# A change to a kernel

A Trainium2 kernel in raw Bass for eight cores. Each change is traced through the code before it is run; then its result is given, and at the end why.

## The inputs

From the reference program:

~~~python
kernel_name = 'mk_sandwich_d1_jaxref_1024_9f56c7'
def setup_inputs(seed: int = 0):
    np.random.seed(seed)
    _w = jnp.asarray
    def _L0_attn_setup():
        import jax, jax.numpy as jnp
        import numpy as np
        EPS = 1e-06
        def _phi(x):
            return jax.nn.elu(x) + 1.0
        key = jax.random.key(seed)
        k1, k2, k3, k4, k5 = jax.random.split(key, 5)
        B, S, H, Dh = (4, 4096, 16, 64)
        E = H * Dh
        query = jax.random.normal(k1, (B, S, E), dtype=jnp.float32)
        scale = 1.0 / np.sqrt(Dh)
        Wq = jax.random.normal(k2, (H, Dh, Dh), dtype=jnp.float32) * scale
        Wk = jax.random.normal(k3, (H, Dh, Dh), dtype=jnp.float32) * scale
        Wv = jax.random.normal(k4, (H, Dh, Dh), dtype=jnp.float32) * scale
        Wo = jax.random.normal(k5, (E, E), dtype=jnp.float32) * (1.0 / np.sqrt(E))
        return {'query': query, 'Wq': Wq, 'Wk': Wk, 'Wv': Wv, 'Wo': Wo}
    _L0_attn_in = _L0_attn_setup()
    def _L0_ffn_setup():
        import jax, jax.numpy as jnp
        import numpy as np
        D_MODEL = 1024
        key = jax.random.key(seed)
        k_x, k_w, k_a1, k_a2 = jax.random.split(key, 4)
        x = jax.random.normal(k_x, (4, 2048, D_MODEL), dtype=jnp.float32)
        weight = jax.random.normal(k_w, (D_MODEL, D_MODEL), dtype=jnp.float32) * 0.02
        aux_weight1 = jax.random.normal(k_a1, (D_MODEL, D_MODEL), dtype=jnp.float32) * 0.02
        aux_weight2 = jax.random.normal(k_a2, (D_MODEL, D_MODEL), dtype=jnp.float32) * 0.02
        bias = jnp.zeros((D_MODEL,), dtype=jnp.float32)
        return {'x': x, 'weight': weight, 'aux_weight1': aux_weight1, 'aux_weight2': aux_weight2, 'bias': bias}
    _L0_ffn_in = _L0_ffn_setup()
    _d = {
        "L0_attn_query": _L0_attn_in["query"],
        "L0_attn_Wq": _L0_attn_in["Wq"],
        "L0_attn_Wk": _L0_attn_in["Wk"],
        "L0_attn_Wv": _L0_attn_in["Wv"],
        "L0_attn_Wo": _L0_attn_in["Wo"],
        "L0_ffn_weight": _L0_ffn_in["weight"],
        "L0_ffn_aux_weight1": _L0_ffn_in["aux_weight1"],
        "L0_ffn_aux_weight2": _L0_ffn_in["aux_weight2"],
        "L0_ffn_bias": _L0_ffn_in["bias"],
    }
    _x0 = _d["L0_attn_query"]
    _d["L0_attn_query"] = jax.random.normal(jax.random.fold_in(jax.random.key(seed), 1), (16, 2048, 1024), dtype=_x0.dtype)
    del _x0
    return _d
~~~

## The kernel

This version passes the check below. Parts that the changes do not touch are left out, as marked.

~~~python
import numpy as np
import concourse.bass as bass
import concourse.mybir as mybir
from concourse.bass_utils import run_bass_kernel_spmd
from contextlib import ExitStack
F32 = mybir.dt.float32
BF16 = mybir.dt.bfloat16
AF = mybir.ActivationFunctionType
ALU = mybir.AluOpType
D = 1024
NCH = 8
NCORES = 8
SEQ_PER_CORE = 2
SEQLEN = 2048
NT = SEQLEN // 128
NG = SEQ_PER_CORE * NT
ROWS = SEQ_PER_CORE * SEQLEN
# ... lines 18 to 20 left out
B0 = 24
SLOTS = B0 + NG + 3
FIRST_Q = 8
FIRST_P = 16
NSTAGE = 2 * NCH
def k_tile(T):
    if 0 <= T < B0 + 4:
        return T
    return T - 2 if B0 + 6 <= T < B0 + 10 else None
def q_at(T):
    s = T - B0
# ... lines 32 to 36 left out
def den_at(T):
    s = T - B0
    if T == 17:
        return 0
    return s // 4 + 1 if s % 4 == 0 and 0 <= s <= 24 else None
def scale_at(T):
    s = T - B0
    if T in (21, 22):
        return 0, T - 21
    return (s // 4 + 1, s % 4 - 2) if 0 <= s < 28 and s % 4 >= 2 else None
def kv_at(T):
    s = T - B0
    if T < B0:
# ... lines 50 to 52 left out
def b_tile(T):
    return T - B0 if B0 <= T < B0 + NG else None
def b_tiles(T):
    s = T - B0
    if s == NG - 2:
        return [NG - 2, NG - 1]
    return [s] if 0 <= s < NG - 2 else []
def build_nc():
# ... lines 61 to 65 left out
    wo_d = nc.dram_tensor("wo", [D, D], F32, kind="ExternalInput").ap()
    wt_d = nc.dram_tensor("wt", [D, D], F32, kind="ExternalInput").ap()
# ... lines 68 to 71 left out
    y_d = nc.dram_tensor("y", [ROWS, D], F32, kind="ExternalOutput").ap()
    rden_d = nc.dram_tensor("rden_scratch", [NG // 4, 16, 512], BF16).ap()
    A = nc.alloc_sbuf_tensor
# ... lines 75 to 78 left out
    eye_b = A("eye_b", [128, 128], BF16)
# ... lines 80 to 90 left out
    x1_b = [late[:, i * D:(i + 1) * D] for i in range(5)]
    t_b = [late[:, (5 + i) * D:(6 + i) * D] for i in range(2)]
    xn2_b = [big_aq[:, (14 + i) * D:(15 + i) * D] for i in range(2)]
    xn2t_b = [A(f"xn2t_b{i}", [128, D], BF16) for i in range(2)]
    xa_b = [first.bitcast(F32)[:, i * D:(i + 1) * D] for i in range(3)]
    xn_b = [first[:, (6 + i) * D:(7 + i) * D] for i in range(2)] + [A("xn_b2", [128, D], BF16)[:]]
# ... lines 97 to 101 left out
    rdbc_b = A("rdbc_b", [128, NCH * 512], BF16)
    junk_b = A("junk_b", [128, D], BF16)
    bias_b = xb_b[(NSTAGE + 1) % 3]
# ... lines 105 to 114 left out
    nm1_s = A("nm1_s", [128, NG], F32)
    bn_s = [A(f"bn_s{i}", [128, 12], F32) for i in range(2)]
    ag_s = [A(f"ag_s{i}", [128, 2], F32) for i in range(2)]
    sw_s = [A(f"sw_s{i}", [128, 1], F32) for i in range(2)]
    nw_s = [A(f"nw_s{i}", [128, 1], F32) for i in range(2)]
    ve_s = A("ve_s", [128, 4], F32)
    r1_s = [A(f"r1_s{i}", [128, 1], F32) for i in range(2)]
    ss_s = [A(f"ss_s{i}", [128, 4], F32) for i in range(2)]
    r2_s = [A(f"r2_s{i}", [128, 1], F32) for i in range(2)]
    r3_s = [A(f"r3_s{i}", [128, 1], F32) for i in range(2)]
    mb3_s = [A(f"mb3_s{i}", [128, 1], F32) for i in range(2)]
    r4_s = [A(f"r4_s{i}", [128, 1], F32) for i in range(2)]
    mb4_s = [A(f"mb4_s{i}", [128, 1], F32) for i in range(2)]
    PS_K = nc.alloc_psum_tensor("PS_K", [128, D], F32)
    PS_G = nc.alloc_psum_tensor("PS_G", [128, D], F32)
# ... lines 130 to 143 stand in the diff
    def rows(g):
        return slice(g * 128, (g + 1) * 128)
    with ExitStack() as st:
        def sem(name):
            return st.enter_context(nc.semaphore(name))
        s_xa = [sem(f"xa_loaded{i}") for i in range(3)]
# ... lines 150 to 157 stand in the diff
        g_const = sem("pool_const")
        g_s = sem("pool_small")
        g_xn = sem("pool_xn")
        g_w = sem("pool_weight_centred")
        g_r2 = sem("pool_r2")
# ... lines 163 to 168 stand in the diff
        v_ag = sem("dve_ag")
        v_kf = sem("dve_kf")
        v_gz = sem("dve_gz")
# ... lines 172 to 181 stand in the diff
        a_rk = sem("act_relu_k")
        a_ex = sem("act_exp_k")
        a_rl = sem("act_relu_q")
        a_eq = sem("act_exp_q")
        a_gt = sem("act_gt")
        a_kvt = sem("act_kvt")
        a_kv = sem("act_kv_half")
        a_den = sem("act_den")
        a_s2 = sem("act_ss2")
        a_s3 = sem("act_ss3")
# ... lines 192 to 197 stand in the diff
        p_kvt = sem("pe_kvt")
        p_qp = sem("pe_q_piece")
        p_pp = sem("pe_p_piece")
        p_kv = sem("pe_kv_half")
        p_q = sem("pe_q")
        p_d = sem("pe_den")
        p_a = sem("pe_a")
        p_h = sem("pe_h")
        st.enter_context(nc.allow_low_precision(
            "deliberate bf16 matmul-operand casts; fp32 accumulation and elementwise math"))
        st.enter_context(nc.allow_non_contiguous_dma("broadcasts and small spreads"))
        block = st.enter_context(nc.Block())
        def xb_index(g):
            return NSTAGE + 2 + g
# ... lines 212 to 216 left out
        def _(e):
# ... lines 218 to 220 left out
            def stage(n):
                if n >= 3:
                    e.wait_ge(g_w, n - 2)
                elif n == 2:
                    e.wait_ge(v_w, 2)
                src, i = wt_d if n < NCH else wo_d, n + 1
                e.dma_start(out=xb_b[i % 3][:], in_=src[rows(n % NCH), :]).then_inc(s_xb[i % 3], 16)
            def load_bias():
                e.wait_ge(g_w, NSTAGE - 2)
                e.dma_start(out=bias_b[:], in_=bias_d.broadcast_to([128, D])
                            ).then_inc(s_xb[(NSTAGE + 1) % 3], 16)
            def load_b(g):
                n = xb_index(g)
                if g < 2:
                    e.wait_ge(g_w, NSTAGE - 1 + g)
                elif g == 2:
                    e.wait_ge(v_p, 2 * NCH)
# ... lines 238 to 257 stand in the diff
                    e.wait_ge(v_rd, b)
                e.dma_start(out=den_r[:], in_=den_s.rearrange("h (a b) -> h a b", b=64)
                            ).then_inc(s_den, 16)
            def keep(b):
# ... lines 262 to 270 stand in the diff
            for T in range(-1, SLOTS):
                s = T - B0
# ... lines 273 to 283 stand in the diff
                    load_bias()
                if T in (NSTAGE, NSTAGE + 1):
# ... lines 286 to 298 stand in the diff
        def _(e):
            n_small = [0]
            def small(inst):
                inst.then_inc(g_s, 1)
                n_small[0] += 1
            def settle():
                e.wait_ge(g_s, n_small[0])
            def load(name, dst, src):
                e.dma_start(out=dst, in_=src).then_inc(s_w[name], 16)
            def big(name, dst, src):
                load(name, dst.rearrange("p (c n) -> p c n", c=NCH),
                     src.rearrange("(c p) n -> p c n", p=128))
            def rstd(k, dst, var, scale):
                ve = ve_s[:, k:k + 1]
                small(e.tensor_scalar(ve, var, scale, float(EPS_LN), ALU.mult, ALU.add))
                settle()
                return e.tensor_tensor(dst, ve, pw_s[:], ALU.pow)
            def norm1(g):
# ... lines 317 to 319 left out
                small(e.tensor_scalar(nm1_s[:, g:g + 1], ag_s[j][:, 0:1], -1.0, 0.0,
                                      ALU.mult, ALU.add))
# ... lines 322 to 325 left out
                e.tensor_scalar(xn_b[g % 3], xa_b[g % 3], nm1_s[:, g:g + 1], r1_s[j][:],
                                ALU.add, ALU.mult).then_inc(g_xn, 1)
            def centre(n):
                j = n % 2
                e.wait_ge(a_sw, n + 1)
                small(e.tensor_scalar(nw_s[j][:], sw_s[j][:], -1.0 / D, 0.0, ALU.mult, ALU.add))
# ... lines 332 to 334 left out
                e.tensor_scalar(chunk(dst, n % NCH, D), xb_b[(n + 1) % 3][:], nw_s[j][:], 1.0,
                                ALU.add, ALU.mult).then_inc(g_w, 1)
            def rstd4(g):
                j = g % 2
                e.wait_ge(a_s4, g + 1)
                if g >= 2:
                    e.wait_ge(v_y, g - 1)
                rstd(3, r4_s[j][:], ss_s[j][:, 3:4], 1.0 / D ** 3).then_inc(g_r4, 1)
            def shift4(g):
                j = g % 2
                e.wait_ge(g_r4, g + 1)
                small(e.tensor_scalar(mb4_s[j][:], ss_s[j][:, 2:3], r4_s[j][:], -1.0 / D,
                                      ALU.mult, ALU.mult))
                settle()
                e.wait_ge(a_s3, g + 1)
# ... lines 350 to 355 stand in the diff
                if g >= 2:
                    e.wait_ge(v_x1, g - 1)
                if g:
                    e.wait_ge(g_r2, g)
                rstd(1, r2_s[j][:], ss_s[j][:, 0:1], 1.0 / D).then_inc(g_r2, 1)
            def norm3(g):
                j = g % 2
                e.wait_ge(a_s3, g + 1)
                small(rstd(2, r3_s[j][:], ss_s[j][:, 1:2], 1.0 / D))
                settle()
                small(e.tensor_scalar(mb3_s[j][:], nm1_s[:, g:g + 1], r3_s[j][:], float(ALPHA),
# ... lines 367 to 373 stand in the diff
            e.memset(ones_b[:], 1.0).then_inc(g_const, 1)
            big("a1", big_a1, a1_d)
            load("wq", wq_b[:], wq_d)
            load("wv", wv_b[:], wv_d)
            big("a2", a2_b, a2_d)
            e.wait_ge(g_const, 2)
            norm1(0)
            for T in range(SLOTS):
                s = T - B0
                if T < B0 and k_tile(T + 1) is not None:
# ... lines 384 to 394 stand in the diff
                for g in b_tiles(T)[:1]:
# ... lines 396 to 420 stand in the diff
                    i = mm(chunk(PS_K, c), xnt[:, c * SEQLEN + t * 128:c * SEQLEN + (t + 1) * 128],
                           chunk(wk_b, c), True, True)
                i.then_inc(p_k, 1)
                k_free[0] = (a_ex, g + 1)
            def gram(g):
                t = g % NT
                e.wait_ge(v_kf, g + 1)
                if g == NT:
                    e.wait_ge(v_gz, 1)
                for c in range(NCH):
                    for k in range(2):
                        hs = slice(c * 128 + 64 * k, c * 128 + 64 * (k + 1))
                        mm(PS_G[64 * k:64 * (k + 1), c * 64:(c + 1) * 64], kf_b[g % 2][:, hs],
                           xn_b[g % 3][:, hs], t == 0 and c == 0, t == NT - 1)
                for c in range(NCH):
                    i = mm(PS_G[:, 512 + c:513 + c], chunk(kf_b[g % 2], c), ones_b[:, 0:1],
                           t == 0 and c == 0, t == NT - 1)
                i.then_inc(p_g, 1)
# ... lines 439 to 445 stand in the diff
            def kv_t(seq):
                e.wait_ge(a_gt, seq + 1)
# ... lines 448 to 460 stand in the diff
                        e.wait_ge((a_kv, v_kv)[h], n)
                    mm(ps_kv[seq][:, h * 512:(h + 1) * 512], chunk(gt_b, c),
                       chunk(wo_b, c, D)[:, h * 512:(h + 1) * 512], True, True).then_inc(p_kv, 1)
            def q_half(i, h):
                if i == 0 and h == 0:
                    e.wait_ge(s_w["a1"], 16)
                    e.wait_ge(g_w, NCH)
                if i:
                    e.wait_ge(v_q, 2 * i - 1 + h)
                for k in range(NCH):
                    r = mm(PS_H[:, h * 512:(h + 1) * 512],
                           chunk(big_a1, k, D)[:, i * 128:(i + 1) * 128],
                           chunk(big_wt, k, D)[:, h * 512:(h + 1) * 512], k == 0, k == NCH - 1)
                r.then_inc(p_qp, 1)
            def p_half(i, h):
                if i == 0:
                    e.wait_ge(s_w["a2"], 16)
                    e.wait_ge(v_q, 2 * NCH)
                else:
                    e.wait_ge(v_p, 2 * i - 1 + h)
                for k in range(NCH):
                    r = mm(PS_H[:, h * 512:(h + 1) * 512],
                           chunk(q_b, k, D)[:, i * 128:(i + 1) * 128],
                           chunk(a2_b, k, D)[:, h * 512:(h + 1) * 512], k == 0, k == NCH - 1)
# ... lines 485 to 492 stand in the diff
                for c2 in range(2):
                    c = 2 * p + c2
                    r = mm(chunk(PS_K, c2, 512), chunk(wq_b, c),
                           xnt[:, c * SEQLEN + b * 512:c * SEQLEN + (b + 1) * 512], True, True)
                r.then_inc(p_q, 1)
                k_free[0] = (a_eq, i + 1)
            def den(b, s):
                e.wait_ge(v_qf, 4 * b + 4)
                e.wait_ge(v_gz, b // 4 + 1)
                if b == 0:
                    e.wait_ge(a_xt, NT)
                elif s < 3:
                    e.wait_ge(v_p, 2 * NCH)
                else:
                    e.wait_ge(a_t, s - 2)
                for c in range(NCH):
                    r = mm(ps_den(b), chunk(zblk_b, c, 16), chunk(qf_b[b % 3], c, 512),
                           c == 0, c == NCH - 1)
                r.then_inc(p_d, 1)
            def attend(g):
# ... lines 513 to 524 stand in the diff
                        r = mm(ps_att(g)[:, h * 512:(h + 1) * 512], qf_b[b % 3][:, lo:lo + 128],
# ... lines 526 to 534 stand in the diff
                        e.wait_ge(a_t, g - 1)
                    elif g == NG - 9:
# ... lines 537 to 544 stand in the diff
                           chunk(p_b, c, D)[:, h * 512:(h + 1) * 512], c == 0, c == NCH - 1)
                if h:
                    r.then_inc(p_h, 1)
            e.wait_ge(v_w, 2)
            for T in range(SLOTS):
# ... lines 550 to 558 stand in the diff
                if FIRST_Q <= T < FIRST_Q + NCH:
                    q_half(T - FIRST_Q, 0)
                if FIRST_P <= T < FIRST_P + NCH:
                    p_half(T - FIRST_P, 0)
                if T == 18 or s == 12:
# ... lines 564 to 581 stand in the diff
                    if k_tile(T) is not None:
                        k_feat(k_tile(T))
                    if last is not None:
                        gram(last)
                else:
                    if last is not None:
                        gram(last)
                    if k_tile(T) is not None:
                        k_feat(k_tile(T))
                if len(steps) > 1:
                    q_step(steps[1])
                if T == 17 or s == 11:
                    gram_t(seq)
                if T == 17:
                    den(0, s)
        @block.vector
        def _(e):
            def stats1(g):
                j = g % 2
                wait_xa(e, g)
                if g >= 2:
                    e.wait_ge(g_xn, g - 1)
                e.bn_stats(bn_s[j][:, 0:6], xa_b[g % 3][:, 0:512])
                e.bn_stats(bn_s[j][:, 6:12], xa_b[g % 3][:, 512:1024]).then_inc(v_bn, 1)
                e.wait_ge(v_bn, g + 1)
                e.bn_aggr(ag_s[j][:], bn_s[j][:]).then_inc(v_ag, 1)
            def kf(g):
                j = g % 2
                e.wait_ge(a_ex, g + 1)
# ... lines 611 to 616 stand in the diff
                dst = chunk(qf_b[i // 4 % 3], i % 4, D)
                e.scalar_tensor_tensor(dst, exq_b[i % 2][:], 1.0, dst, ALU.min, ALU.add
                                       ).then_inc(v_qf, 1)
            def gram_out(seq):
                e.wait_ge(p_g, (seq + 1) * NT)
                if seq:
                    e.wait_ge(p_gt, seq)
                    e.wait_ge(p_d, 4 * seq)
                for k in range(2):
                    e.tensor_copy(
                        bass.AP(gblk_b, 64 * k * 1025, [[1024, 64], [128, NCH], [1, 64]]),
                        bass.AP(PS_G, 64 * k * 1024, [[1024, 64], [64, NCH], [1, 64]]))
                    i = e.tensor_copy(bass.AP(zblk_b, 64 * k * 128 + k, [[128, 64], [18, NCH]]),
                                      bass.AP(PS_G, 64 * k * 1024 + 512, [[1024, 64], [1, NCH]]))
                i.then_inc(v_gz, 1)
            def q_out(i, h):
                hs = slice(h * 512, (h + 1) * 512)
                e.wait_ge(p_qp, 2 * i + h + 1)
                e.tensor_copy(chunk(q_b, i, D)[:, hs], PS_H[:, hs]).then_inc(v_q, 1)
            def p_out(i, h):
                hs = slice(h * 512, (h + 1) * 512)
                e.wait_ge(p_pp, 2 * i + h + 1)
                if i == 0:
                    wait_xb(e, NSTAGE + 1)
                e.scalar_tensor_tensor(chunk(p_b, i, D)[:, hs], bias_b[:, hs], 1.0 / (ALPHA * D),
                                       PS_H[:, hs], ALU.mult, ALU.add).then_inc(v_p, 1)
            def kv_out(seq, c):
                e.wait_ge(p_kv, 2 * (seq * NCH + c) + 2)
                e.tensor_copy(chunk(kv_b[seq], c, D)[:, 512:1024], ps_kv[seq][:, 512:1024]
                              ).then_inc(v_kv, 1)
            def recip(b):
                e.wait_ge(s_den, 16 * (b + 1))
                if b:
                    e.wait_ge(s_rden, 16 * b)
                e.reciprocal(rden_r[:], den_r[:]).then_inc(v_rd, 1)
            def scale_q(b, half):
                e.wait_ge(s_rdbc, 32 * (b + 1))
                e.wait_ge(p_d, b + 1)
                for p in (2 * half, 2 * half + 1):
                    e.tensor_tensor(chunk(qf_b[b % 3], p, D), chunk(qf_b[b % 3], p, D),
                                    chunk(rdbc_b, p, D), ALU.mult).then_inc(v_q2, 1)
            def resid(g):
                e.wait_ge(p_a, g + 1)
                wait_xb(e, xb_index(g))
                e.wait_ge(g_r2, g + 1)
                if g >= 5:
                    e.wait_ge(s_out[g % 5], 16 * (g // 5))
                e.scalar_tensor_tensor(x1_b[g % 5], ps_att(g)[:], r2_s[g % 2][:],
                                       xb_b[xb_index(g) % 3][:], ALU.mult, ALU.add
                                       ).then_inc(v_x1, 1)
            def finish(g):
                e.wait_ge(g_x1, g + 1)
# ... lines 669 to 674 stand in the diff
            e.wait_ge(s_w["eye"], 16)
            e.tensor_copy(eye_b[:], eye_f[:]).then_inc(v_w, 1)
            stats1(0)
            wait_xb(e, 0)
            e.tensor_copy(wk_b[:], xb_b[0][:]).then_inc(v_w, 1)
            e.wait_ge(v_const, 3)
            for T in range(SLOTS):
                s = T - B0
# ... lines 683 to 692 stand in the diff
                if FIRST_Q <= T < FIRST_Q + NCH:
                    q_out(T - FIRST_Q, 0)
                if FIRST_P <= T < FIRST_P + NCH:
                    p_out(T - FIRST_P, 0)
                if T < B0 and k_tile(T - 1) is not None:
                    kf(k_tile(T - 1))
                if kvs[0] is not None:
# ... lines 700 to 705 stand in the diff
                    q_out(T - FIRST_Q, 1)
                if FIRST_P <= T < FIRST_P + NCH:
# ... lines 708 to 720 stand in the diff
                if len(q_at(T)) > 1:
                    qf(q_at(T)[1])
        @block.scalar
        def _(e):
            def load_a(g):
# ... lines 726 to 740 stand in the diff
                    e.wait_ge(*last_junk[0])
                return junk_b[:]
# ... lines 743 to 750 stand in the diff
                if n >= 2:
                    e.wait_ge(g_w, n - 1)
                e.activation(junk(), xb_b[(n + 1) % 3][:], AF.Identity,
                             accum_out=sw_s[n % 2][:]).then_inc(a_sw, 1)
                last_junk[0] = (a_sw, n + 1)
            def phi_k(g):
                e.wait_ge(p_k, g + 1)
                if g >= 2:
                    e.wait_ge(p_g, g - 1)
                    e.wait_ge(v_kf, g - 1)
                e.activation(kf_b[g % 2][:], PS_K[:], AF.Relu).then_inc(a_rk, 1)
                e.activation(ex_b[g % 2][:], PS_K[:], AF.Exp).then_inc(a_ex, 1)
            def phi_q(i):
                b = i // 4
                e.wait_ge(p_q, i + 1)
                if b >= 3:
                    e.wait_ge(p_a, 4 * (b - 2))
                e.activation(chunk(qf_b[b % 3], i % 4, D), PS_K[:], AF.Relu).then_inc(a_rl, 1)
# ... lines 769 to 771 left out
            def gram_t_out(seq):
# ... lines 773 to 775 left out
                e.activation(gt_b[:], ps_gt[seq], AF.Copy).then_inc(a_gt, 1)
            def kv_t_out(seq):
                e.wait_ge(p_kvt, seq + 1)
                e.wait_ge(a_gt, seq + 1)
                e.activation(gt_b[:], ps_kv[seq][:], AF.Copy).then_inc(a_kvt, 1)
            def kv_out(seq, c):
                e.wait_ge(p_kv, 2 * (seq * NCH + c) + 1)
                if seq and c == 0:
                    e.wait_ge(p_g, NG)
                e.activation(chunk(kv_b[seq], c, D)[:, 0:512], ps_kv[seq][:, 0:512], AF.Copy
                             ).then_inc(a_kv, 1)
            def den_out(b):
# ... lines 788 to 790 left out
                e.activation(den_s[:], ps_den(b), AF.Identity, bias=epsa_s[0:16, :]
                             ).then_inc(a_den, 1)
            def tanh(g):
                j = g % 2
                e.wait_ge(p_h, g + 1)
                if g >= 2:
                    e.wait_ge(v_y, g - 1)
                e.activation(t_b[j], ps_ffn(g)[:], AF.Tanh, accum_out=ss_s[j][:, 2:3]).then_inc(a_t, 1)
            def square4(g):
                j = g % 2
                e.wait_ge(a_t, g + 1)
                if g >= 2:
                    e.wait_ge(g_r4, g - 1)
                e.activation(junk(), t_b[j], AF.Square, bias=ss_s[j][:, 2:3], scale=-float(D),
                             accum_out=ss_s[j][:, 3:4]).then_inc(a_s4, 1)
                last_junk[0] = (a_s4, g + 1)
            def square2(g):
# ... lines 808 to 811 left out
                e.activation(junk(), ps_att(g)[:], AF.Square, accum_out=ss_s[j][:, 0:1]
                             ).then_inc(a_s2, 1)
                last_junk[0] = (a_s2, g + 1)
            def square3(g):
                j = g % 2
                e.wait_ge(v_x1, g + 1)
                if g >= 2:
                    e.wait_ge(g_xn2, g - 1)
                e.activation(junk(), x1_b[g % 5], AF.Square, bias=nm1_s[:, g:g + 1],
                             accum_out=ss_s[j][:, 1:2]).then_inc(a_s3, 1)
                last_junk[0] = (a_s3, g + 1)
            for g in range(3):
                load_a(g)
            e.wait_ge(v_const, 3)
            e.activation(warm_s[:], epsa_s[:], AF.Exp)
            for T in range(SLOTS):
                s = T - B0
# ... lines 829 to 838 stand in the diff
                if b_tile(T - 3) is not None and k_tile(T - 1) is None:
                    square4(s - 3)
                for g in b_tiles(T)[:1]:
                    square2(g)
                if b_tile(T - 3) is not None and k_tile(T - 1) is not None:
                    square4(s - 3)
                if den_at(T) is not None and T >= B0:
                    den_out(den_at(T))
                if T == 18 or s == 12:
                    kv_t_out(seq)
                if kvs[0] is not None:
                    kv_out(seq, kvs[0])
                if q_at(T):
                    phi_q(q_at(T)[0])
                if T < NSTAGE:
                    weight_sums(T)
                if kvs[1] is not None:
                    kv_out(seq, kvs[1])
                for g in b_tiles(T)[:1]:
# ... lines 858 to 864 stand in the diff
                    phi_q(q_at(T)[1])
                if T == 17 or s == 11:
# ... lines 867 to 874 stand in the diff
    f32 = np.float32
    x = np.ascontiguousarray(np.asarray(L0_attn_query, dtype=f32))
    Wq = np.asarray(L0_attn_Wq, dtype=f32)
    Wk = np.asarray(L0_attn_Wk, dtype=f32)
    Wv = np.asarray(L0_attn_Wv, dtype=f32)
    wq = np.zeros((128, NCH, 128), dtype=f32)
    wk = np.zeros((128, NCH, 128), dtype=f32)
    wv = np.zeros((128, NCH, 128), dtype=f32)
    for c in range(NCH):
        for k in range(2):
            s = slice(64 * k, 64 * k + 64)
            wq[s, c, s] = Wq[2 * c + k]
            wk[s, c, s] = Wk[2 * c + k]
# ... lines 888 to 914 left out
~~~

## The check

Each version is built for the chip and then run in the instruction-level simulator with its race detector on. The run must end, and the outputs must be finite and agree with the reference within bounds. A version can fail by a data race, a semaphore race, a deadlock, NaN or inf, wrong values, a read of memory that it has not written, or a refusal by the build. The simulator fills memory that was never written with NaN and refuses most reads of bytes that still belong to an earlier tile.

## Change 1, to the kernel above

~~~diff
--- before.py
+++ after.py
@@ -130,14 +130,26 @@
     PS_A = nc.alloc_psum_tensor("PS_A", [128, D], F32)
     PS_H = nc.alloc_psum_tensor("PS_H", [128, D], F32)
     ps_t = [PS_A[:, i * 512:(i + 1) * 512].bitcast(BF16) for i in range(2)]
-    ps_gt = [ps_t[0], PS_G[:, 0:512].bitcast(BF16)]
+    ps_th = [PS_H[:, i * 512:(i + 1) * 512].bitcast(BF16) for i in range(2)]
+    ps_tg = PS_G[:, 0:512].bitcast(BF16)
+    ps_gt = [ps_t[0], ps_tg]
     ps_kv = [PS_A, PS_G]
     def ps_att(g):
         return PS_G if g > NT and g % 2 else PS_A
     def ps_ffn(g):
         return PS_K if g >= NG - 10 and g % 2 else PS_H
     def ps_den(b):
-        return (PS_A if b == 0 else PS_H)[0:16, 512:1024]
+        return PS_A[0:16, 512:1024] if b == 0 else PS_H[0:16, 0:512]
+    def ps_turn(g):
+        if g < NT:
+            return ps_t[g % 2]
+        if g < B0:
+            return ps_t[0]
+        return ps_th[1 if g == B0 else 0]
+    def ps_turn2(g):
+        if g < NT:
+            return ps_th[1]
+        return ps_tg if ps_att(g) is PS_G else ps_t[0]
     xnt3 = xnt.rearrange("p (c n) -> p c n", c=NCH)
     def chunk(buf, c, n=128):
         return buf[:, c * n:(c + 1) * n]
@@ -150,8 +162,7 @@
         s_xb = [sem(f"xb_loaded{i}") for i in range(3)]
         s_out = [sem(f"out_stored{i}") for i in range(5)]
         s_w = {n: sem(f"loaded_{n}") for n in ("eye", "wq", "wv", "a1", "a2")}
-        s_ta = [sem(f"xn_transposed{i}") for i in range(2)]
-        s_t2 = [sem(f"xn2_transposed{i}") for i in range(2)]
+        s_last = sem("last_half_stored")
         s_den = sem("den_spread")
         s_rden = sem("rden_stored")
         s_rdbc = sem("rden_broadcast")
@@ -163,6 +174,7 @@
         g_xn2 = sem("pool_xn2")
         g_r4 = sem("pool_r4")
         g_x1 = sem("pool_x1_shifted")
+        g_m4 = sem("pool_last_mean")
         v_const = sem("dve_const")
         v_w = sem("dve_eye_wk")
         v_bn = sem("dve_bn")
@@ -172,10 +184,13 @@
         v_q = sem("dve_q_piece")
         v_p = sem("dve_p_piece")
         v_kv = sem("dve_kv_half")
+        v_t2 = sem("dve_xn2t")
         v_qf = sem("dve_qf")
         v_rd = sem("dve_rden")
         v_q2 = sem("dve_qf_scaled")
         v_x1 = sem("dve_x1")
+        v_c4 = sem("dve_last_centred")
+        v_yh = sem("dve_last_half")
         v_y = sem("dve_y")
         a_xt = sem("act_xnt")
         a_sw = sem("act_weight_sums")
@@ -192,6 +207,7 @@
         a_t = sem("act_tanh")
         a_s4 = sem("act_ss4")
         p_t1 = sem("pe_t1")
+        p_t2 = sem("pe_t2")
         p_k = sem("pe_k")
         p_g = sem("pe_g")
         p_gt = sem("pe_gt")
@@ -238,20 +254,6 @@
                 else:
                     e.wait_ge(v_x1, g - 2)
                 e.dma_start(out=xb_b[n % 3][:], in_=x_d[rows(g), :]).then_inc(s_xb[n % 3], 16)
-            def turn_a(g):
-                t = g % NT
-                e.wait_ge(g_xn, g + 1)
-                e.wait_ge(p_q, t // 4 * 4 + 4)
-                e.wait_ge(p_k, t + 1 if t < 2 else g - 1)
-                e.dma_start_transpose(out=xnt3[:, :, t * 128:(t + 1) * 128], in_=xn_b[g % 3]
-                                      ).then_inc(s_ta[g % 2], 16)
-            def turn2(g):
-                j = g % 2
-                e.wait_ge(g_xn2, g + 1)
-                if g >= 2:
-                    e.wait_ge(p_h, g - 1)
-                e.dma_start_transpose(out=xn2t_b[j].rearrange("p (c n) -> p c n", c=NCH),
-                                      in_=xn2_b[j]).then_inc(s_t2[j], 16)
             def spread(b):
                 e.wait_ge(a_den, b + 1)
                 if b:
@@ -262,9 +264,25 @@
                 e.wait_ge(v_rd, b + 1)
                 e.dma_start(out=rden_d[b].rearrange("h (a b) -> (h a) b", b=64), in_=rden_r[:]
                             ).then_inc(s_rden, 16)
+            def broadcast(b):
+                e.wait_ge(s_rden, 16 * (b + 1))
+                if b:
+                    e.wait_ge(v_q2, 4 * b)
+                src = rden_d[b].rearrange("(c two) n -> two c n", two=2)
+                for k in range(2):
+                    e.dma_start(
+                        out=rdbc_b[64 * k:64 * (k + 1), :].rearrange("p (c n) -> p c n", c=NCH),
+                        in_=src[k:k + 1].broadcast_to([64, NCH, 512])).then_inc(s_rdbc, 16)
             def store(g):
                 e.wait_ge(v_y, g + 1)
                 e.dma_start(out=y_d[rows(g), :], in_=x1_b[g % 5]).then_inc(s_out[g % 5], 16)
+            def store_last():
+                g = NG - 1
+                e.wait_ge(v_yh, 1)
+                e.dma_start(out=y_d[rows(g), 0:512], in_=x1_b[g % 5][:, 0:512]).then_inc(s_last, 16)
+                e.wait_ge(v_y, g + 1)
+                e.dma_start(out=y_d[rows(g), 512:1024], in_=x1_b[g % 5][:, 512:1024]
+                            ).then_inc(s_out[g % 5], 16)
             load_first()
             for n in range(3):
                 stage(n)
@@ -273,11 +291,6 @@
                 b = den_at(T - 1)
                 if b is not None:
                     keep(b)
-                for g in b_tiles(T - 1):
-                    turn2(g)
-                u = k_tile(T + 1)
-                if u is not None and u >= NT:
-                    turn_a(u)
                 if 3 <= T + 3 < NSTAGE:
                     stage(T + 3)
                 if T == NSTAGE - 2:
@@ -286,13 +299,18 @@
                     load_b(T - NSTAGE)
                 if T == B0 - 1:
                     load_b(2)
+                if b is not None:
+                    broadcast(b)
                 b = den_at(T)
                 if b is not None:
                     spread(b)
                 if s >= 0 and s + 3 < NG:
                     load_b(s + 3)
-                if b_tile(T - 3) is not None:
+                if s - 3 == NG - 1:
+                    store_last()
+                elif b_tile(T - 3) is not None:
                     store(s - 3)
+            e.wait_ge(s_last, 16)
             for i in range(5):
                 e.wait_ge(s_out[i], 16 * ((NG - i + 4) // 5))
         @block.gpsimd
@@ -350,6 +368,11 @@
                 e.wait_ge(g_xn2, g + 1)
                 e.tensor_scalar(x1_b[g % 5], x1_b[g % 5], mb4_s[j][:], 1.0,
                                 ALU.add, ALU.mult).then_inc(g_x1, 1)
+            def mean4():
+                g = NG - 1
+                e.wait_ge(a_t, g + 1)
+                e.tensor_scalar(mb4_s[g % 2][:], ss_s[g % 2][:, 2:3], -1.0 / D, 0.0,
+                                ALU.mult, ALU.add).then_inc(g_m4, 1)
             def rstd2(g):
                 j = g % 2
                 e.wait_ge(a_s2, g + 1)
@@ -367,7 +390,7 @@
                                       ALU.mult, ALU.add))
                 settle()
                 if g >= 2:
-                    e.wait_ge(s_t2[j], 16 * (g // 2))
+                    e.wait_ge(p_t2, g - 1)
                 e.tensor_scalar(xn2_b[j], x1_b[g % 5], r3_s[j][:], mb3_s[j][:],
                                 ALU.mult, ALU.add).then_inc(g_xn2, 1)
             e.memset(pw_s[:], -0.5).then_inc(g_const, 1)
@@ -384,11 +407,15 @@
                     norm1(k_tile(T + 1))
                 if T < NSTAGE:
                     centre(T)
+                if s - 3 == NG - 1:
+                    mean4()
+                for g in b_tiles(T - 1)[1:]:
+                    norm3(g)
                 if b_tile(T - 3) is not None:
                     rstd4(s - 3)
                 for g in b_tiles(T)[:1]:
                     rstd2(g)
-                if b_tile(T - 3) is not None:
+                if b_tile(T - 3) is not None and s - 3 < NG - 1:
                     shift4(s - 3)
                 if T >= B0 and k_tile(T + 1) is not None:
                     norm1(k_tile(T + 1))
@@ -396,25 +423,50 @@
                     norm3(g)
                 for g in b_tiles(T)[1:]:
                     rstd2(g)
-                    norm3(g)
         @block.tensor
         def _(e):
             def mm(out, lhsT, rhs, start, stop):
                 return e.matmul(out, lhsT, rhs, start=start, stop=stop, skip_group_check=True)
             k_free = [None]
             def t1(g):
+                s = g - B0 if g < B0 + 4 else g + 2 - B0
                 e.wait_ge(g_xn, g + 1)
-                if g >= 2:
+                if g >= NT:
+                    e.wait_ge(a_xt, g)
+                elif g >= 2:
                     e.wait_ge(a_xt, g - 1)
+                if g == 18:
+                    e.wait_ge(a_gt, 1)
+                elif g == 19:
+                    e.wait_ge(a_kvt, 1)
+                elif 19 < g < B0:
+                    e.wait_ge(a_kv, 2 * (g - 19))
+                elif g >= B0:
+                    if s < 3:
+                        e.wait_ge(v_p, 2 * NCH)
+                    else:
+                        e.wait_ge(a_t, s - 2)
+                    if s == 1:
+                        e.wait_ge(a_den, 2)
+                    elif s and s % 4 == 0:
+                        e.wait_ge(a_den, s // 4 + 2)
                 for c in range(NCH):
-                    i = e.transpose(chunk(ps_t[g % 2], c), chunk(xn_b[g % 3], c), eye_b[:])
+                    i = e.transpose(chunk(ps_turn(g), c), chunk(xn_b[g % 3], c), eye_b[:])
                 i.then_inc(p_t1, 1)
+            def t2(g):
+                e.wait_ge(g_xn2, g + 1)
+                if g == 0:
+                    e.wait_ge(a_xt, B0 + 1)
+                if g < 2:
+                    e.wait_ge(v_p, 2 * NCH)
+                elif g < NT:
+                    e.wait_ge(a_t, g - 1)
+                for c in range(NCH):
+                    i = e.transpose(chunk(ps_turn2(g), c), chunk(xn2_b[g % 2], c), eye_b[:])
+                i.then_inc(p_t2, 1)
             def k_feat(g):
                 t = g % NT
-                if g < NT:
-                    e.wait_ge(a_xt, g + 1)
-                else:
-                    e.wait_ge(s_ta[g % 2], 16 * (t // 2 + 1))
+                e.wait_ge(a_xt, g + 1)
                 if g:
                     e.wait_ge(*k_free[0])
                 for c in range(NCH):
@@ -439,7 +491,7 @@
             def gram_t(seq):
                 e.wait_ge(v_gz, seq + 1)
                 if seq == 0:
-                    e.wait_ge(a_xt, NT)
+                    e.wait_ge(a_xt, NT + 2)
                 for c in range(NCH):
                     i = e.transpose(chunk(ps_gt[seq], c), chunk(gblk_b, c), eye_b[:])
                 i.then_inc(p_gt, 1)
@@ -448,13 +500,16 @@
                 if seq == 0:
                     e.wait_ge(s_w["wv"], 16)
                     e.wait_ge(a_den, 1)
+                    e.wait_ge(a_xt, NT + 3)
                 for c in range(NCH):
                     i = mm(chunk(ps_kv[seq], c), chunk(wv_b, c), chunk(gt_b, c), True, True)
                 i.then_inc(p_kvt, 1)
             def kv_piece(seq, c):
                 e.wait_ge(a_kvt, seq + 1)
-                if seq == 0 and c == 0:
-                    e.wait_ge(g_w, NSTAGE)
+                if seq == 0:
+                    e.wait_ge(a_xt, NT + 4 + c // 2)
+                    if c == 0:
+                        e.wait_ge(g_w, NSTAGE)
                 n = seq * NCH + c
                 for h in range(2):
                     if n:
@@ -485,8 +540,7 @@
                 r.then_inc(p_pp, 1)
             def q_step(i):
                 b, p = i % NT // 4, i % 4
-                if i < NT:
-                    e.wait_ge(a_xt, 4 * b + 4)
+                e.wait_ge(a_xt, i // 4 * 4 + 4)
                 if i == 0:
                     e.wait_ge(s_w["wq"], 16)
                 e.wait_ge(*k_free[0])
@@ -513,12 +567,15 @@
                 b, seq, t = g // 4, g // NT, g % NT
                 e.wait_ge(v_q2, 4 * b + 4)
                 if t == 0:
+                    e.wait_ge(a_xt, (B0, NG)[seq])
                     e.wait_ge(a_kv, NCH * (seq + 1))
                     e.wait_ge(v_kv, NCH * (seq + 1))
                 if g > NT + 1:
                     e.wait_ge(v_x1, g - 1)
                 elif g:
                     e.wait_ge(v_x1, g)
+                if g > NT + 1:
+                    e.wait_ge(v_t2, g - 1)
                 for h in range(2):
                     for c in range(NCH):
                         lo = c * 512 + t % 4 * 128
@@ -526,9 +583,13 @@
                                chunk(kv_b[seq], c, D)[:, h * 512:(h + 1) * 512],
                                c == 0, c == NCH - 1)
                 r.then_inc(p_a, 1)
-            def ffn_half(g, h, b):
+            def ffn_half(g, h, b, u):
                 if h == 0:
-                    e.wait_ge(s_t2[g % 2], 16 * (g // 2 + 1))
+                    e.wait_ge(v_t2, g + 1)
+                    if u is not None:
+                        e.wait_ge(a_xt, u + 1)
+                    if b is not None:
+                        e.wait_ge(a_den, b + 1)
                     if g == 0:
                         e.wait_ge(v_p, 2 * NCH)
                     elif g > NG - 9:
@@ -537,8 +598,8 @@
                         e.wait_ge(a_eq, NG)
                     else:
                         e.wait_ge(a_t, g)
-                elif b is not None:
-                    e.wait_ge(a_den, b + 1)
+                elif g + 1 < NT:
+                    e.wait_ge(v_t2, g + 2)
                 ps = ps_ffn(g)
                 for c in range(NCH):
                     r = mm(ps[:, h * 512:(h + 1) * 512], chunk(xn2t_b[g % 2], c),
@@ -550,9 +611,9 @@
                 s = T - B0
                 last, b, steps = k_tile(T - 1), den_at(T), q_at(T)
                 seq, kvs = kv_at(T)
-                if T < NT:
+                if T < B0:
                     t1(T)
-                for g in b_tiles(T):
+                for g in b_tiles(T)[:1]:
                     attend(g)
                 if b is not None and T >= B0:
                     den(b, s)
@@ -564,18 +625,26 @@
                     kv_t(seq)
                 if kvs[0] is not None:
                     kv_piece(seq, kvs[0])
+                if T >= B0 and k_tile(T) is not None:
+                    t1(k_tile(T))
                 if steps:
                     q_step(steps[0])
+                if b_tile(T - 1) is not None and s - 1 < NT:
+                    t2(s - 1)
                 if FIRST_Q <= T < FIRST_Q + NCH:
                     q_half(T - FIRST_Q, 1)
                 if FIRST_P <= T < FIRST_P + NCH:
                     p_half(T - FIRST_P, 1)
                 if b_tile(T - 2) is not None:
-                    ffn_half(s - 2, 0, b)
+                    ffn_half(s - 2, 0, b, k_tile(T))
                 if kvs[1] is not None:
                     kv_piece(seq, kvs[1])
+                if b_tile(T - 1) is not None and s - 1 >= NT:
+                    t2(s - 1)
                 if b_tile(T - 2) is not None:
-                    ffn_half(s - 2, 1, b)
+                    ffn_half(s - 2, 1, b, k_tile(T))
+                for g in b_tiles(T)[1:]:
+                    attend(g)
                 if kvs[2] is not None:
                     kv_piece(seq, kvs[2])
                 if T < B0:
@@ -611,6 +680,11 @@
                 e.wait_ge(a_rk, g + 1)
                 e.scalar_tensor_tensor(kf_b[j][:], ex_b[j][:], 1.0, kf_b[j][:], ALU.min, ALU.add
                                        ).then_inc(v_kf, 1)
+            def xn2t(g):
+                e.wait_ge(p_t2, g + 1)
+                if g >= 2:
+                    e.wait_ge(p_h, g - 1)
+                e.tensor_copy(xn2t_b[g % 2][:], ps_turn2(g)).then_inc(v_t2, 1)
             def qf(i):
                 e.wait_ge(a_eq, i + 1)
                 e.wait_ge(a_rl, i + 1)
@@ -669,6 +743,21 @@
                 e.wait_ge(g_r4, g + 1)
                 e.scalar_tensor_tensor(x1_b[g % 5], t_b[g % 2], r4_s[g % 2][:], x1_b[g % 5],
                                        ALU.mult, ALU.add).then_inc(v_y, 1)
+            def finish_last():
+                g = NG - 1
+                spare = (g + 1) % 5
+                e.wait_ge(g_m4, 1)
+                e.wait_ge(s_out[spare], 16 * ((g - 4) // 5 + 1))
+                e.tensor_scalar(x1_b[spare], t_b[g % 2], mb4_s[g % 2][:], 1.0, ALU.add, ALU.mult
+                                ).then_inc(v_c4, 1)
+                e.wait_ge(v_c4, 1)
+                e.wait_ge(g_r4, g + 1)
+                e.wait_ge(g_xn2, g + 1)
+                for h in range(2):
+                    hs = slice(h * 512, (h + 1) * 512)
+                    i = e.scalar_tensor_tensor(x1_b[g % 5][:, hs], x1_b[spare][:, hs], r4_s[g % 2][:],
+                                               x1_b[g % 5][:, hs], ALU.mult, ALU.add)
+                    i.then_inc((v_yh, v_y)[h], 1)
             e.memset(gblk_b[:], 0.0).then_inc(v_const, 1)
             e.memset(zblk_b[:], 0.0).then_inc(v_const, 1)
             e.memset(epsa_s[:], float(EPS_ATTN)).then_inc(v_const, 1)
@@ -683,10 +772,10 @@
                 seq, kvs = kv_at(T)
                 if T == 17 or s == 11:
                     gram_out(seq)
+                if k_tile(T + 1) is not None:
+                    stats1(k_tile(T + 1))
                 if T >= B0 and k_tile(T - 1) is not None:
                     kf(k_tile(T - 1))
-                if k_tile(T + 1) is not None:
-                    stats1(k_tile(T + 1))
                 b = den_at(T - 1)
                 if b is not None:
                     recip(b)
@@ -700,6 +789,8 @@
                     kv_out(seq, kvs[0])
                 if scale_at(T) is not None and scale_at(T)[1]:
                     scale_q(*scale_at(T))
+                if b_tile(T - 1) is not None and s - 1 < NT:
+                    xn2t(s - 1)
                 for g in b_tiles(T)[:1]:
                     resid(g)
                 if FIRST_Q <= T < FIRST_Q + NCH:
@@ -708,13 +799,17 @@
                     p_out(T - FIRST_P, 1)
                 if q_at(T):
                     qf(q_at(T)[0])
+                if b_tile(T - 1) is not None and s - 1 >= NT:
+                    xn2t(s - 1)
                 if kvs[1] is not None:
                     kv_out(seq, kvs[1])
                 if scale_at(T) is not None and not scale_at(T)[1]:
                     scale_q(*scale_at(T))
                 if kvs[2] is not None:
                     kv_out(seq, kvs[2])
-                if b_tile(T - 3) is not None:
+                if s - 3 == NG - 1:
+                    finish_last()
+                if b_tile(T - 3) is not None and s - 3 < NG - 1:
                     finish(s - 3)
                 for g in b_tiles(T)[1:]:
                     resid(g)
@@ -726,15 +821,6 @@
                 if g >= 3:
                     e.wait_ge(g_xn, g - 2)
                 e.dma_start(out=xa_b[g % 3], in_=x_d[rows(g), :]).then_inc(s_xa[g % 3], 16)
-            def broadcast(b):
-                e.wait_ge(s_rden, 16 * (b + 1))
-                if b:
-                    e.wait_ge(v_q2, 4 * b)
-                src = rden_d[b].rearrange("(c two) n -> two c n", two=2)
-                for k in range(2):
-                    e.dma_start(
-                        out=rdbc_b[64 * k:64 * (k + 1), :].rearrange("p (c n) -> p c n", c=NCH),
-                        in_=src[k:k + 1].broadcast_to([64, NCH, 512])).then_inc(s_rdbc, 16)
             last_junk = [None]
             def junk():
                 if last_junk[0]:
@@ -743,8 +829,11 @@
             def cache(g):
                 t = g % NT
                 e.wait_ge(p_t1, g + 1)
+                if g >= NT:
+                    e.wait_ge(p_q, t // 4 * 4 + 4)
+                    e.wait_ge(p_k, t + 1)
                 e.activation(xnt3[:, :, t * 128:(t + 1) * 128],
-                             ps_t[g % 2].rearrange("p (c n) -> p c n", c=NCH),
+                             ps_turn(g).rearrange("p (c n) -> p c n", c=NCH),
                              AF.Copy).then_inc(a_xt, 1)
             def weight_sums(n):
                 wait_xb(e, n + 1)
@@ -829,10 +918,12 @@
                 seq, kvs = kv_at(T)
                 if b_tile(T - 3) is not None:
                     tanh(s - 3)
+                for g in b_tiles(T - 1)[1:]:
+                    square3(g)
                 if k_tile(T - 1) is not None:
                     phi_k(k_tile(T - 1))
-                if T < NT:
-                    cache(T)
+                if k_tile(T) is not None:
+                    cache(k_tile(T))
                 u = k_tile(T)
                 if u is not None and u + 3 < NG:
                     load_a(u + 3)
@@ -858,7 +949,6 @@
                     square3(g)
                 for g in b_tiles(T)[1:]:
                     square2(g)
-                    square3(g)
                 if kvs[2] is not None:
                     kv_out(seq, kvs[2])
                 if len(q_at(T)) > 1:
@@ -867,8 +957,6 @@
                     gram_t_out(seq)
                 if T == 17:
                     den_out(0)
-                if den_at(T - 1) is not None:
-                    broadcast(den_at(T - 1))
     return nc
 def kernel(L0_attn_query, L0_attn_Wq, L0_attn_Wk, L0_attn_Wv, L0_attn_Wo,
            L0_ffn_weight, L0_ffn_aux_weight1, L0_ffn_aux_weight2, L0_ffn_bias):
~~~

### Trace

1. The diff, hunk by hunk.
 - PSUM views: `ps_th` (PS_H halves) and `ps_tg` (PS_G bank 0) are added. `ps_den(b>0)` moves to PS_H bank 0. `ps_turn` and `ps_turn2` pick the transpose targets.
 - Semaphores: `s_ta` and `s_t2` go. `s_last`, `g_m4`, `v_t2`, `v_c4`, `v_yh`, `p_t2` arrive.
 - SP: `turn_a` and `turn2` are removed, `broadcast` arrives from ACT, `store_last` is added.
 - Pool: `mean4` is added, `norm3` of the second tile moves a slot later, and its xn2_b wait becomes `p_t2`.
 - PE: `t1` covers all 32 tiles, `t2` is new, and `a_xt`, `a_den`, `v_t2` waits are added to `gram_t`, `kv_t`, `kv_piece`, `q_step`, `attend`, `ffn_half`.
 - DVE: `xn2t` and `finish_last` are added, and `stats1` is placed before `kf`.
 - ACT: `cache` runs for every k tile, `square3` of the last tile moves, and `broadcast` leaves.

2. Slots: B0=24, NG=32, SLOTS=59. `k_tile(T)` is T for 0..27, None for 28 and 29, and T-2 for 30..33, giving tiles 28..31. `den_at` gives 0 at T=17, then 1, 2, 3 at T=24, 28, 32, and so on up to 7 at s=24.

3. First trips, T=0..15: tiles alternate over the halves of PS_A with `a_xt >= g-1`, as before. T=16: t1(16) goes to `ps_t[0]` and waits a_xt 16, so cache(14) and cache(15) are finished.

4. Does cache(16) on ACT wait for PE work that ACT itself must feed later? It needs `p_q` 4 and `p_k` 1. The old `k_feat(16)` waited on PE for a DMA that also needed `p_q` 4, so q_step(3) stood ahead of k_feat(16) on PE. Its `k_free` names at most phi_k(15) or an earlier phi_q, and these precede cache(16) on ACT. The same argument covers p_q 8 at T=20 and p_q 12 at T=24.

5. PS_A bank 0 between T=17 and T=23. t1(17) waits a_xt 17. `gram_t(0)` waits a_xt 18. t1(18) waits a_gt 1. `kv_t(0)` waits a_xt 19 and a_den 1. t1(19) waits a_kvt 1. t1(20) to t1(23) wait a_kv 2, 4, 6, 8, and `kv_piece` c waits a_xt 20+c//2. That fits two pieces a slot over T=19..22. The lines of `kv_at` that fix this are left out, so no claim rests on them.

6. T=24 (s=0): attend(0) takes PS_A after `a_xt >= 24`. den(1,0) writes PS_H bank 0 after v_p 16, and t1(24) takes `ps_th[1]`, the other bank. On ACT, cache(24) precedes den_out(1). t1(24) has no `a_den` wait, since `s == 1` and `s and s % 4 == 0` are both false at s=0, so ACT proceeds.

7. T=25 (s=1): t1(25) goes to PS_H bank 0 with `a_den >= 2`. That is met by den_out(1), which ACT ran in the previous slot. t2(0) takes `ps_th[1]` after a_xt 25, so cache(24) has read it.

8. T=26: t2(1) overwrites `ps_th[1]`, which xn2t(0) reads on DVE, with no direct v_t2 wait. Is the overwrite ordered? t2(1) waits g_xn2 2; norm3(1) waits a_s3 2; square3(1) waits v_x1 2; resid(1) is issued on DVE after xn2t(0) in slot s=1, on a strict-FIFO queue as the Trainium skill's PSUM page states for VectorE. The chain holds on queue order; completion order of the two DVE operations rests on that FIFO.

9. ffn(0) at s=2 writes both halves of PS_H. Half 0 waits v_t2 1 and a_xt 27 (t1(26) read out), and half 1 waits v_t2 2. At s=3, t1(27) and t2(2) wait a_t 1, which is tanh(0), the first item of ACT's slot. Clean.

10. T=28 (s=4): den(2) takes PS_H bank 0 after a_t 2, and ffn(2) half 0 waits a_den 3. There is no k tile in this slot, so ACT reaches den_out(2) with no `cache` in front.

11. T=30 and T=31: tiles 28 and 29 have s=6 and s=7, with waits a_t 4 and a_t 5. Neither is a multiple of 4. cache(28) asks p_q 16, again earlier on PE by the argument of step 4.

12. T=32 (s=8): k_tile(32)=30 and den_at(32)=3, so a k tile and a den share a slot and a bank. In `t1(30)`, `s = g + 2 - B0` = 8, so it executes `e.wait_ge(a_den, s // 4 + 2)`, which is a_den >= 4. On PE, den(3,8) stands ahead of it and writes PS_H bank 0; t1(30) targets the same bank. The wait is needed for that bank, but can ACT meet it?

13. a_den is raised only in `den_out`: at T=17, 24, 28, 32, giving 1, 2, 3, 4. The fourth increment is therefore den_out(3) in ACT's slot T=32.

14. ACT's order in that slot is tanh(5), phi_k(29), `cache(k_tile(T))` = cache(30), load_a if any, square2(8), square4(5), then `den_out(den_at(T))`. `cache(30)` begins with `e.wait_ge(p_t1, g + 1)`, that is p_t1 >= 31.

15. p_t1 rises by one per `t1`: tiles 0..29 give 30, and the 31st increment comes from t1(30) itself, whose transposes sit behind a_den >= 4. PE waits for den_out(3); ACT cannot reach den_out(3) before cache(30) finishes; cache(30) waits for t1(30). Could another call raise either counter? `t1` is called at the slot head only for T < 24 and otherwise once per k tile, and the other `den_out` call is `if T == 17`. The cycle is closed on every schedule.

16. The remaining places. `broadcast(b)` on SP runs after `keep(b)`, and `b` still holds den_at(T-1). At T=25 it needs v_q2 4, from T=21 and 22. `store_last`, `mean4` and `finish_last` act at s=34, past the stall. `finish_last` orders its two steps through v_c4, and its spare buffer, x1_b[2], waits s_out for tile 27. New operands are SBUF for Pool, PSUM reads for DVE and ACT, and bf16 transposes of unit step, so no refusal is seen.

17. Weighing. The slots before T=32 show no unordered PSUM reuse in the printed lines, and the riskiest, t2(1) over xn2t(0), closes through v_x1. The PE/ACT cycle at T=32 does not depend on timing. The forecast is a deadlock: PE held at t1(30) on a_den, and ACT held at cache(30) on p_t1.

Verdict before the run: it deadlocks (chance of passing: 3 in 100).

### Result

The version deadlocked.

~~~text
DeadlockException: Deadlock detected!
simulate(): machine quiescent with 5 timeline(s) still parked — deadlock:
  Core 0: ACT waits for PE, PE waits for ACT.
  Core 0: ACT is stuck at I-6563 (EventSemaphore, just before kernel.py:835): pe_t1 (Sem160) is 30 and must be >= 31. PE I-3653 (Matmult, kernel.py:454) would add 1, but comes 8 instructions after I-3645, where PE is stuck; 1 more instruction would add to it.
  Core 0: PE is stuck at I-3645 (EventSemaphore, just before kernel.py:454): act_den (Sem155) is 3 and must be >= 4. ACT I-6577 (Activation, kernel.py:880) would add 1, but comes 14 instructions after I-6563, where ACT is stuck; 4 more instructions would add to it.
  Core 0: SP is stuck at I-137 (EventSemaphore, just before kernel.py:261): act_den (Sem155) is 3 and must be >= 4. ACT I-6577 (Activation, kernel.py:880) would add 1, but comes 14 instructions after I-6563, where ACT is stuck; 4 more instructions would add to it.
  Core 0: DVE is stuck at I-5601 (EventSemaphore, just before kernel.py:687): pe_t2 (Sem161) is 7 and must be >= 8. PE I-3667 (Matmult, kernel.py:465) would add 1, but comes 22 instructions after I-3645, where PE is stuck; 24 more instructions would add to it.
  Core 0: PL is stuck at I-819 (EventSemaphore, just before kernel.py:331): act_ss4 (Sem159) is 5 and must be >= 6. ACT I-6574 (Activation, kernel.py:893) would add 1, but comes 11 instructions after I-6563, where ACT is stuck; 26 more instructions would add to it.
~~~

## Trying a fix

Steps 12 to 15 found this: ACT holds `cache(30)` at pe_t1 30 of 31, and PE holds `t1(30)` at act_den 3 of 4. Since `t1(30)` needs `den_out(3)`'s bank, ACT must run `den_out` before `cache` in any slot with both; SP, DVE and Pool stall behind.

~~~diff
--- before.py
+++ after.py
@@ -923,4 +923,7 @@
                 if k_tile(T - 1) is not None:
                     phi_k(k_tile(T - 1))
+                den_first = T >= B0 and den_at(T) is not None and k_tile(T) is not None
+                if den_first:
+                    den_out(den_at(T))
                 if k_tile(T) is not None:
                     cache(k_tile(T))
@@ -934,5 +937,5 @@
                 if b_tile(T - 3) is not None and k_tile(T - 1) is not None:
                     square4(s - 3)
-                if den_at(T) is not None and T >= B0:
+                if den_at(T) is not None and T >= B0 and not den_first:
                     den_out(den_at(T))
                 if T == 18 or s == 12:
~~~

At T=32, `tanh(5)` supplies a_t 6, PE runs `den(3, 8)` ahead of `t1(30)`, and `den_out(3)` then raises a_den to 4 before ACT asks for p_t1 31. T=24 takes the same order, where `den(1, 0)` also precedes `t1(24)`. Counts and the bank's guard stay. The main risk is a fault in the slots after T=32 that the stall hid; the printed waits there close. Chance of passing: 85 in 100.

The patched version passed the check.

The run confirms that the patched version completes and matches; it was not run on a chip. The patch cures the cycle and keeps every transpose and bank of the change. "ACT must run `den_out` before `cache` in any slot with both" is too wide: `t1(24)` takes `ps_th[1]` without an a_den wait, so T=24 needed no new order. There the patch gives up running `cache(24)` ahead of `den_out(1)`; adding `T > B0` to `den_first` would keep that, untested.

## Why change 1 failed

The rule comes from the code: where a bank passes from one producer to the next, the drain that frees it may not be issued behind a wait for the next producer's result. Before the change `cache` ran only for `T < NT`, and DMA turned the later tiles in `turn_a`, so no `cache` stood ahead of a `den_out` at T >= B0. Tile 30 alone takes the `s % 4 == 0` branch, and program order fixes both sides, so every schedule stalls. A chip would hang too: the Trainium skill's page on hangs lists unsatisfiable semaphore waits as a cause (not run).

The trace in hindsight. The forecast of a deadlock was right, and steps 12 to 15 decided it. The message shows the two counts and the order on each engine; the shared bank is read from `ps_den` and `ps_turn`. Steps 4 and 11 leaned on `q_at`, whose body is left out, and step 5 on `kv_at`, which step 5 admits. ACT had passed `cache(28)` and `cache(29)`, so p_q 16 was met. The lines of step 8's ordering of `t2(1)` after `xn2t(0)` stay unchanged in the patched version, which passed with the race detector on.

To carry over. When a change makes two results share a buffer, such as a PSUM bank, list the program order of the engine that writes them and of the engine that drains them, and check that the drain which frees the buffer for the second result is not issued behind a wait for that second result.
